# A change to a kernel

A Trainium2 kernel in raw Bass for eight cores. Each change is traced through the code before it is run; then its result is given, and at the end why.

## The inputs

From the reference program:

~~~python
kernel_name = 'mk_recurrent_d1_jaxref_1024_83c431'
def setup_inputs(seed: int = 0):
    np.random.seed(seed)
    _w = jnp.asarray
    def _L0_attn_setup():
        import jax, jax.numpy as jnp
        import numpy as np
        D_MODEL = 1024
        NHEAD = 16
        HEAD_DIM = D_MODEL // NHEAD
        WINDOW = 128
        BATCH = 2
        SEQ = 4096
        def _sliding_window_attention(q, k, v, window):
            B, H, S, D = q.shape
            W = window
            nc = S // W
            qc = q.reshape(B, H, nc, W, D)
            kb = k.reshape(B, H, nc, W, D)
            vb = v.reshape(B, H, nc, W, D)
            kprev = jnp.pad(kb, ((0, 0), (0, 0), (1, 0), (0, 0), (0, 0)))[:, :, :-1]
            vprev = jnp.pad(vb, ((0, 0), (0, 0), (1, 0), (0, 0), (0, 0)))[:, :, :-1]
            k2 = jnp.concatenate([kprev, kb], axis=3)
            v2 = jnp.concatenate([vprev, vb], axis=3)
            scores = jnp.einsum('bhcid,bhcjd->bhcij', qc, k2) / jnp.sqrt(jnp.asarray(D, dtype=q.dtype))
            i = jnp.arange(W)[:, None]
            j = jnp.arange(2 * W)[None, :]
            band = (j >= i + 1) & (j <= i + W)
            c = jnp.arange(nc)[:, None, None]
            valid = band[None] & ((c > 0) | (j[None] >= W))
            neg_inf = jnp.asarray(-jnp.inf, dtype=scores.dtype)
            scores = jnp.where(valid[None, None], scores, neg_inf)
            attn = jax.nn.softmax(scores, axis=-1)
            out = jnp.einsum('bhcij,bhcjd->bhcid', attn, v2)
            return out.reshape(B, H, S, D)
        key = jax.random.key(seed)
        kx, kq, kk, kv, ko = jax.random.split(key, 5)
        scale = 0.02
        return {'x': jax.random.normal(kx, (BATCH, SEQ, D_MODEL), dtype=jnp.float32), 'Wq': jax.random.normal(kq, (D_MODEL, D_MODEL), dtype=jnp.float32) * scale, 'Wk': jax.random.normal(kk, (D_MODEL, D_MODEL), dtype=jnp.float32) * scale, 'Wv': jax.random.normal(kv, (D_MODEL, D_MODEL), dtype=jnp.float32) * scale, 'Wo': jax.random.normal(ko, (D_MODEL, D_MODEL), dtype=jnp.float32) * scale}
    _L0_attn_in = _L0_attn_setup()
    def _L0_ffn_setup():
        import jax, jax.numpy as jnp
        import numpy as np
        INT8_MAX = 127.0
        def _absmax_scale(x, axes):
            amax = jnp.max(jnp.abs(x), axis=axes, keepdims=True)
            return jnp.maximum(amax, 1e-12) / INT8_MAX
        key = jax.random.key(seed)
        k1, k2 = jax.random.split(key)
        lhs = jax.random.normal(k1, (4, 8192, 1024), dtype=jnp.float32)
        rhs = jax.random.normal(k2, (1024, 1024), dtype=jnp.float32)
        return {'lhs': lhs, 'rhs': rhs}
    _L0_ffn_in = _L0_ffn_setup()
    _d = {
        "L0_attn_x": _L0_attn_in["x"],
        "L0_attn_Wq": _L0_attn_in["Wq"],
        "L0_attn_Wk": _L0_attn_in["Wk"],
        "L0_attn_Wv": _L0_attn_in["Wv"],
        "L0_attn_Wo": _L0_attn_in["Wo"],
        "L0_ffn_rhs": _L0_ffn_in["rhs"],
    }
    _x0 = _d["L0_attn_x"]
    _d["L0_attn_x"] = jax.random.normal(jax.random.fold_in(jax.random.key(seed), 1), (16, 2048, 1024), dtype=_x0.dtype)
    del _x0
    return _d
~~~

## The kernel

This version passes the check below. Parts that the changes do not touch are left out, as marked.

~~~python
import numpy as np
import ml_dtypes
import concourse.bass as bass
import concourse.mybir as mybir
from concourse.bass_utils import run_bass_kernel_spmd
from contextlib import ExitStack
F32 = mybir.dt.float32
BF16 = mybir.dt.bfloat16
AF = mybir.ActivationFunctionType
ALU = mybir.AluOpType
AX = mybir.AxisListType
MAGIC = 12582912.0
NC = 32
NSEQ = 16
D = 1024
VW = 16 * 65
XS, XR, QLR, VR, NSM = 4, 3, 6, 6, 6
MEAN, VAR, VE, Y0, YT, RSTD, AMAX, MX, LSH, REC, SQN, BNS = 0, 1, 2, 3, 4, 5, 6, 7, 8, 9, 10, 12
SMW = 24
C_MAGIC, C_NHALF, C_RST, C_RAM, C_RSC, C_RS = 144, 146, 148, 156, 164, 176
NPRE, NTL = 6, 4
class Tokens:
    def __init__(self, named=None):
        self.count = {}
        self.named = named if named is not None else {}
        self.emit = named is not None
    def add(self, sem, n, tag):
        c = self.count.get(sem, 0) + n
        self.count[sem] = c
        if tag is not None:
            self.named[(sem, tag)] = c
def halves(k, *idx):
    return [(k, i, h) for i in idx for h in range(2)]
def slot_gaps(c):
    s = c // 2
    x = [("KQ"[c % 2 == 0], s + 1, g) for g in range(4)]
    v, f, o = halves("V", c + 2), halves("F", c), halves("O", c - 1)
    if c == 0:
        return [[g] + halves("TR", i) for i, g in enumerate(halves("V", 4, 5))]
    if c == 1:
        return [halves("TR", 4, 5), halves("TR", 6, 7) + halves("F", 0)[:1], halves("F", 0, 1)[1:3], f[1:]]
    if c == 2:
        o0 = halves("O", 0)
        return [x[:2], x[2:] + o0[:1], o0[1:] + o[:1], o[1:] + f]
    if c == 3:
        return [x[:2], x[2:], f[:1], f[1:] + o]
    if c == NC - 2:
        return [f[:1], f[1:], o[:1], o[1:]]
    if c == NC - 1:
        return [f[:1], f[1:], o[:1] + [("TA", c, 0)], o[1:] + [("TA", c, 1)]]
    return [x[:2], x[2:] + v[:1], v[1:] + f[:1], f[1:] + o]
def pe_order():
    one = lambda gs: [("G", [g], range(8)) for g in gs]
    ks = lambda k, s: [(k, s, g) for g in range(4)]
    out = one(halves("TX", 0, 1))
    out += [("G", ks("Q", 0), range(5))] + one(halves("TX", 2)) + [("G", ks("Q", 0), range(5, 7))]
    out += one(halves("TX", 3)) + [("G", ks("Q", 0), range(7, 8))]
    out += one(ks("Q", 1)) + one(halves("TL", 0))
    out += [("G", ks("K", 0), range(8))]
    out += one(ks("K", 1)) + one(halves("TL", 1, 2))
    out += [("G", halves("V", 0, 1), range(8))] + one(halves("TX", 4) + halves("V", 2))
    out += one(halves("TX", 5) + halves("TL", 3) + halves("V", 3))
    for c in range(NC):
        for b, gap in enumerate(slot_gaps(c)):
            out.append(("S", c, b))
            if b:
                out.append(("A", c, b - 1))
            elif c:
                out.append(("A", c - 1, 3))
            out += one(gap)
    last = halves("O", NC - 1)
    out += [("A", NC - 1, 3)] + one([("TA", NC - 1, 2)])
    out += [("G", [g], range(6)) for g in last] + one([("TA", NC - 1, 3)])
    out += [("G", [g], range(6, 8)) for g in last]
    return out
def evacuator(g):
    k, i, h = g
    if k in ("TX", "TL", "TR"):
        return "av"[h == 0]
    return "v" if k in "FO" else "a"
def build():
    nc = bass.Bass("TRN2", target_bir_lowering=False)
    dram = lambda n, shp, dt, k="ExternalInput": nc.dram_tensor(n, shp, dt, kind=k).ap()
    x_h = dram("x", [NC * 128, D], F32)
    w_hs = [dram(n, [D, D], F32) for n in ("wqt", "wkt", "wvt", "wot")]
    rhst_h = dram("rhst", [D, D], F32)
    mask_h = dram("mask", [128, 256], BF16)
    ident_h = dram("ident", [128, 128], BF16)
    rs_h = dram("rs_scratch", [D], F32, "Internal")
    y_h = dram("y", [NC * 128, D], F32, "ExternalOutput")
    order = pe_order()
    groups = list(dict.fromkeys(g for o in order if o[0] == "G" for g in o[1]))
    early = [g for g in groups if g[0] in ("TX", "TL")]
    bank, before = {}, {}
    for r, gs in enumerate(([g for g in groups if g not in early], early)):
        for i, g in enumerate(gs):
            bank[g] = 4 * r + i % 4
            if i >= 4:
                before[g] = gs[i - 4]
    with ExitStack() as es:
        sb = lambda n, cols, dt: es.enter_context(nc.sbuf_tensor(n, [128, cols], dt))
# ... lines 102 to 104 left out
        xr = [sb(f"xr{i}", 1024, F32) for i in range(XR)]
# ... lines 106 to 113 left out
        ao = [sb(f"ao{i}", 1024, BF16) for i in range(2)]
        aot = [sb(f"aot{i}", 1024, BF16) for i in range(2)]
        zb, tb = sb("zz", 1024, F32), sb("tt", 1024, F32)
        zz, tt = [[t[:, h * 512:(h + 1) * 512] for h in range(2)] for t in (zb, tb)]
        gg = [sb(f"gg{i}", 1024, F32) for i in range(2)]
        rsb = sb("rsb", 1024, F32)
        mask = sb("mask_s", 256, BF16)
        ident = sb("ident_s", 128, BF16)
        sm = sb("sm", 192, F32)
        ps = lambda n, cols: es.enter_context(nc.psum_tensor(n, [128, cols], F32))
        pj = [ps(f"pj{i}", 512) for i in range(4)]
        psc = ps("psc", 1024)
        pav = [ps(f"pav{i}", 512) for i in range(2)]
        banks = [p[:] for p in pj + pav] + [psc[:, 0:512], psc[:, 512:1024]]
        names = ["t", "a", "v", "p", "lm", "li", "rsw", "rsr", "stl"]
        names += [f"w{w}{k}" for w in "qkvo" for k in range(8)]
        names += [f"lx{i}" for i in range(XS)] + [f"lr{i}" for i in range(XR)] + [f"st{i}" for i in range(XR)]
        names += [f"{n}{i}" for n in ("txn", "tql", "tao") for i in range(2)]
        names += [f"rh{i}" for i in range(7)]
        S = {n: es.enter_context(nc.semaphore("s_" + n)) for n in names}
        nc.const_aps.register(F32, MAGIC, sm[:, C_MAGIC:C_MAGIC + 1])
        block = es.enter_context(nc.Block())
        tok = [Tokens()]
        def op(fn, sem=None, tag=None, n=1):
            if tok[0].emit:
                i = fn()
                if sem is not None:
                    i.then_inc(S[sem], n)
            if sem is not None:
                tok[0].add(sem, n, tag)
        def need(eng, sem, tag):
            if tok[0].emit:
                eng.wait_ge(S[sem], tok[0].named[(sem, tag)])
        def landed(eng, sem, nth):
            if tok[0].emit:
                eng.wait_ge(S[sem], 16 * (nth + 1))
        def own(eng, sem):
            if tok[0].emit:
                eng.wait_ge(S[sem], tok[0].count[sem])
        def col(c, k, n=1):
            b = (c % NSM) * SMW + k
            return sm[:, b:b + n]
        def view(t, off, *dims):
            return bass.AP(t, off, [[t.shape[1], 128]] + [list(d) for d in dims])
        stage = [xr[0], xr[1], xr[2], gg[0], gg[1], zb, tb]
        rst_bf = [aot[0], aot[1], ao[1]]
        def emptied(eng, g):
            need(eng, evacuator(g), ("ev",) + g)
        def load_x(sync, c):
            if c >= XS:
                need(sync, "v", ("ql", c - XS))
            op(lambda: sync.dma_start(xs[c % XS][:], x_h[c * 128:(c + 1) * 128, :]), f"lx{c % XS}", c, 16)
        def load_xr(sync, c):
            if c >= XR:
                landed(sync, f"st{c % XR}", c // XR - 1)
            elif c < 3:
                need(sync, "v", ("rcast", 7))
            op(lambda: sync.dma_start(xr[c % XR][:], x_h[c * 128:(c + 1) * 128, :]), f"lr{c % XR}", c, 16)
        def t_xn(sync, c):
            need(sync, "v", ("xn", c))
            sp = c // 2 - 2
            need(sync, "t", ("V", 2 * sp + 1, 1))
            need(sync, "t", ("K", sp, 3))
            o = view(xnt[(c // 2) % 2], (c % 2) * 128, (256, 8), (1, 128))
            op(lambda: sync.dma_start_transpose(o, view(xnr[c % 2], 0, (128, 8), (1, 128))), f"txn{c % 2}", c, 16)
        def t_ql(sync, c):
            need(sync, "v", ("ql", c))
            if c >= QLR:
                need(sync, "t", ("F", c - QLR, 1))
            op(lambda: sync.dma_start_transpose(view(qlt[c % QLR], 0, (128, 8), (1, 128)),
                                                view(qlr[c % 2], 0, (128, 8), (1, 128))), f"tql{c % 2}", c, 16)
        def t_ao(sync, c):
            need(sync, "v", ("norm", c, 3))
            need(sync, "t", ("O", c - 2, 1) if c >= 2 else ("TR", 6 + c, 1))
            op(lambda: sync.dma_start_transpose(view(aot[c % 2], 0, (128, 8), (1, 128)),
                                                view(ao[c % 2], 0, (128, 8), (1, 128))), f"tao{c % 2}", c, 16)
        def store(sync, c):
            need(sync, "p", ("add", c, 1))
            op(lambda: sync.dma_start(y_h[c * 128:(c + 1) * 128, :], xr[c % XR][:]), f"st{c % XR}", c, 16)
        def store_last(sync):
            c = NC - 1
            for h, sem in enumerate((f"st{c % XR}", "stl")):
                need(sync, "pv"[h], ("add", c, h))
                op(lambda h=h: sync.dma_start(y_h[c * 128:(c + 1) * 128, h * 512:(h + 1) * 512],
                                              xr[c % XR][:, h * 512:(h + 1) * 512]), sem, c, 16)
        def load_rh(sync, i):
            if i >= 7:
                need(sync, "v", ("rcast", i - 7))
            op(lambda: sync.dma_start(stage[i % 7][:], rhst_h[i * 128:(i + 1) * 128, :]), f"rh{i % 7}", i, 16)
        def load_rs(sync):
            need(sync, "v", ("rsc", 6))
            op(lambda: sync.dma_start(bass.AP(rs_h.tensor, 0, [[1, 128], [128, 8]]), sm[:, C_RST:C_RST + 8],
                                       allow_slow_non_contiguous=True), "rsw", 0, 16)
            landed(sync, "rsw", 0)
            op(lambda: sync.dma_start(rsb[:], bass.AP(rs_h.tensor, 0, [[0, 128], [1, 1024]])), "rsr", 0, 16)
        def emit_sync(sync):
            for c in range(6):
                load_x(sync, c)
            landed(sync, "wv4", 0)
            for i in range(8):
                load_rh(sync, i)
            t_ql(sync, 4)
            t_ql(sync, 5)
            load_x(sync, 6)
            load_rs(sync)
            for c in range(NC):
                if c:
                    t_ao(sync, c - 1)
                if 2 <= c < NC - 5:
                    load_x(sync, c + 5)
                if c:
                    load_xr(sync, c - 1)
                if c >= 2:
                    store(sync, c - 2)
                if 2 <= c < NC - 4:
                    t_xn(sync, c + 4)
                    t_ql(sync, c + 4)
            load_xr(sync, NC - 1)
            store(sync, NC - 2)
            store_last(sync)
            for i in range(XR):
                landed(sync, f"st{i}", (NC - 1 - i) // XR)
            landed(sync, "stl", 0)
        def bn(v, c):
            landed(v, f"lx{c % XS}", c // XS)
            for h in range(2):
                op(lambda h=h: v.bn_stats(col(c, BNS + 6 * h, 6), xs[c % XS][:, h * 512:(h + 1) * 512]), "v")
            own(v, "v")
            op(lambda: v.bn_aggr(col(c, MEAN, 2), col(c, BNS, 12)), "v", ("bn", c))
        def ev_t(eng, g):
            k, i, h = g
            need(eng, "t", g)
            if k == "TX":
                if i >= 4:
                    need(eng, "t", ("V", 2 * (i // 2 - 2) + 1, 1))
                dst = view(xnt[(i // 2) % 2], (i % 2) * 128 + h * 1024, (256, 4), (1, 128))
            elif k == "TL":
                dst = view(qlt[i % QLR], h * 512, (128, 4), (1, 128))
            elif k == "TR":
                dst = view(qrhs, i * 128 + h * 4096, (1024, 4), (1, 128))
            else:
                dst = view(aot[i % 2], h * 256, (128, 2), (1, 128))
            n = 256 if k == "TA" else 512
            src = banks[bank[g]][:, 0:n // 2].bitcast(BF16).rearrange("p (k t) -> p k t", t=128)
            if evacuator(g) == "v":
                op(lambda: eng.tensor_copy(dst, src), "v", ("ev",) + g)
            else:
                op(lambda: eng.copy(dst, src), "a", ("ev",) + g)
        def xn(v, c):
            need(v, "p", ("rstd", c))
            if 2 <= c < NPRE + 2:
                need(v, "t", ("TX", c - 2, 1))
            elif c >= 2:
                landed(v, f"txn{c % 2}", (c - 2 - NPRE) // 2)
            op(lambda: v.tensor_scalar(xnr[c % 2][:], xs[c % XS][:], col(c, MEAN), col(c, RSTD),
                                       ALU.subtract, ALU.mult), "v", ("xn", c))
        def amax(v, c):
            need(v, "a", ("cen", c))
            op(lambda: v.reduce_max(col(c, AMAX), xs[c % XS][:], AX.X, apply_absolute_value=True), "v")
            need(v, "p", ("rstd", c))
            own(v, "v")
            op(lambda: v.tensor_scalar(col(c, MX), col(c, AMAX), col(c, RSTD), 1e-12, ALU.mult, ALU.max), "v")
            own(v, "v")
            op(lambda: v.reciprocal(col(c, REC), col(c, MX)), "v")
            op(lambda: v.tensor_scalar_mul(col(c, LSH), col(c, MX), 0.5 / 127.0), "v", ("lsh", c))
            own(v, "v")
            op(lambda: v.tensor_scalar(col(c, SQN), col(c, REC), -127.0, col(c, RSTD), ALU.mult, ALU.mult),
               "v", ("sq", c))
        def ql(v, c):
            need(v, "a", ("qp", c))
            if 2 <= c < NTL + 2:
                need(v, "t", ("TL", c - 2, 1))
            elif c >= 2:
                landed(v, f"tql{c % 2}", (c - 2 - NTL) // 2)
            op(lambda: v.tensor_scalar(qlr[c % 2][:], xs[c % XS][:], -MAGIC, None, ALU.add), "v", ("ql", c))
# ... lines 289 to 300 left out
        def norm(v, c, b):
            need(v, "t", ("A", c, b))
            if b == 0:
                if c >= 2:
                    landed(v, f"tao{c % 2}", c // 2 - 1)
                elif c == 1:
                    need(v, "t", ("TR", 5, 1))
            p = pav[b % 2]
            rc = sm[:, C_RS + 4 * (b % 2):C_RS + 4 * (b % 2) + 4]
            op(lambda: v.reciprocal(rc, view(p, 64, (66, 4))), "v")
            own(v, "v")
            op(lambda: v.tensor_tensor(view(ao[c % 2], b * 256, (64, 4), (1, 64)), view(p, 0, (66, 4), (1, 64)),
                                       bass.AP(sm, C_RS + 4 * (b % 2), [[192, 128], [1, 4], [0, 64]]), ALU.mult),
               "v", ("norm", c, b))
        def zev(v, c, h):
            need(v, "t", ("F", c, h))
            if c == 0:
                landed(v, "rsr", 0)
                need(v, "v", ("rcast", 7))
            else:
                need(v, "v", ("g", c - 1, h))
            op(lambda: v.scalar_tensor_tensor(zz[h], banks[bank["F", c, h]], col(c, LSH),
                                              rsb[:, h * 512:(h + 1) * 512], ALU.mult, ALU.mult),
               "v", ("ev", "F", c, h))
        def gate(v, c, h):
            need(v, "a", ("tanh", c, h))
            g = gg[c % 2][:, h * 512:(h + 1) * 512]
            op(lambda: v.scalar_tensor_tensor(g, g, 1.0, zz[h], ALU.add, ALU.mult), "v", ("g", c, h))
        def t1(v, c, h):
            need(v, "t", ("O", c, h))
            need(v, "v", ("g", c, h))
            if c:
                need(v, "p", ("add", c - 1, h))
            op(lambda: v.tensor_tensor(tt[h], banks[bank["O", c, h]], gg[c % 2][:, h * 512:(h + 1) * 512],
                                       ALU.mult), "v", ("ev", "O", c, h))
        def add_last(v):
            c = NC - 1
            landed(v, f"lr{c % XR}", c // XR)
            own(v, "v")
            r = xr[c % XR][:, 512:1024]
            op(lambda: v.tensor_tensor(r, tt[1], r, ALU.add), "v", ("add", c, 1))
        def rabs(v, i):
            landed(v, f"rh{i % 7}", i // 7)
            op(lambda: v.reduce_max(sm[:, C_RAM + i:C_RAM + i + 1], stage[i % 7][:], AX.X,
                                    apply_absolute_value=True), "v")
        def rscale(v, i):
            ram, rsc, rst = [sm[:, o + i:o + i + 2] for o in (C_RAM, C_RSC, C_RST)]
            own(v, "v")
            op(lambda: v.tensor_scalar(ram, ram, 1e-12, None, ALU.max), "v")
            own(v, "v")
            op(lambda: v.reciprocal(rsc, ram), "v")
            op(lambda: v.tensor_scalar_mul(rst, ram, 1.0 / 127.0), "v")
            own(v, "v")
            op(lambda: v.tensor_scalar_mul(rsc, rsc, 127.0), "v", ("rsc", i))
        def rcast(v, i):
            need(v, "a", ("rq", i))
            if i >= 3:
                need(v, "t", ("TR", i - 3, 1))
            op(lambda: v.tensor_scalar(rst_bf[i % 3][:], stage[i % 7][:], -MAGIC, None, ALU.add),
               "v", ("rcast", i))
        def evac_v(v, g):
            k, i, h = g
            if k == "F":
                zev(v, i, h)
            elif k == "O":
                t1(v, i, h)
            elif evacuator(g) == "v":
                ev_t(v, g)
        def emit_vector(v):
            op(lambda: v.memset(sm[:, C_MAGIC:C_MAGIC + 1], MAGIC), "v")
            op(lambda: v.memset(sm[:, C_NHALF:C_NHALF + 1], -0.5), "v", ("const", 0))
            for i in range(VR):
                op(lambda i=i: v.memset(view(vv[i], 64, (65, 16)), 1.0), "v", ("ones", i))
            bn(v, 0)
            bn(v, 1)
            xn(v, 0)
            xn(v, 1)
            evac_v(v, ("TX", 0, 0))
            evac_v(v, ("TX", 1, 0))
            bn(v, 2)
            amax(v, 0)
            xn(v, 2)
            bn(v, 3)
            amax(v, 1)
            xn(v, 3)
            evac_v(v, ("TX", 2, 0))
            evac_v(v, ("TX", 3, 0))
            ql(v, 0)
            amax(v, 2)
            ql(v, 1)
            amax(v, 3)
            evac_v(v, ("TL", 0, 0))
            ql(v, 2)
            bn(v, 4)
            bn(v, 5)
            xn(v, 4)
            xn(v, 5)
            amax(v, 4)
            amax(v, 5)
            evac_v(v, ("TL", 1, 0))
            evac_v(v, ("TL", 2, 0))
            ql(v, 3)
            ql(v, 4)
            rabs(v, 0)
            evac_v(v, ("TX", 4, 0))
            rabs(v, 1)
            rscale(v, 0)
            evac_v(v, ("TX", 5, 0))
            evac_v(v, ("TL", 3, 0))
            ql(v, 5)
            rabs(v, 2)
            rcast(v, 0)
            rabs(v, 3)
            rcast(v, 1)
            rscale(v, 2)
            extra = {(0, 0): [(rcast, 2)], (0, 1): [(rabs, 4), (rabs, 5), (rscale, 4), (rcast, 3)],
                     (0, 2): [(rabs, 6), (rcast, 4)], (0, 3): [(rabs, 7), (rscale, 6), (rcast, 5)],
                     (1, 0): [(rcast, 6), (evac_v, ("TR", 4, 0)), (rcast, 7)]}
            held, gates = None, []
            for c in range(NC):
                ln = 2 <= c < NC - 4
                for b, gap in enumerate(slot_gaps(c)):
# ... lines 423 to 439 left out
                    if ln and b == 1:
                        xn(v, c + 4)
                        amax(v, c + 4)
                    if ln and b == 2:
                        ql(v, c + 4)
                    todo = [g for g in gap if evacuator(g) == "v" and g != ("TR", 4, 0)]
                    if b == 3:
                        held = todo.pop()
                    for g in todo:
                        evac_v(v, g)
                        if g[0] == "F":
                            gates.append(g[1:])
# ... lines 452 to 455 left out
            add_last(v)
        def cen(a, c):
            need(a, "v", ("bn", c))
            need(a, "v", ("xn", c))
            op(lambda: a.activation(xs[c % XS][:], xs[c % XS][:], AF.Identity, scale=-1.0, bias=col(c, MEAN)),
               "a", ("cen", c))
        def qp(a, c):
            need(a, "v", ("sq", c))
            op(lambda: a.activation(xs[c % XS][:], xs[c % XS][:], AF.Copy, scale=col(c, SQN), bias=MAGIC),
               "a", ("qp", c))
        def rq(a, i):
            need(a, "v", ("rsc", i - i % 2))
            st = stage[i % 7]
            op(lambda: a.activation(st[:], st[:], AF.Copy, scale=sm[:, C_RSC + i:C_RSC + i + 1], bias=MAGIC),
               "a", ("rq", i))
        def ev_qk(a, k, s, g):
            need(a, "t", (k, s, g))
            dst = (qt if k == "Q" else kt)[s % 2]
            op(lambda: a.copy(dst[:, g * 512:(g + 1) * 512], banks[bank[k, s, g]]), "a", ("ev", k, s, g))
        def ev_v(a, c, h):
            need(a, "t", ("V", c, h))
            if h == 0 and c < VR:
                need(a, "v", ("ones", c))
            op(lambda: a.copy(view(vv[c % VR], h * 8 * 65, (65, 8), (1, 64)),
                              view(pj[bank["V", c, h]], 0, (64, 8), (1, 64))), "a", ("ev", "V", c, h))
        def ex(a, c, b):
            need(a, "t", ("S", c, b))
            if c:
                need(a, "t", ("A", c - 1, b))
            if c % NSEQ:
                o, i = ee[b][:], psc[:]
            else:
                o, i = view(ee[b], 128, (256, 4), (1, 128)), view(psc, 128, (256, 4), (1, 128))
            op(lambda: a.activation(o, i, AF.Exp, scale=0.125), "a", ("exp", c, b))
        def th(a, c, h):
            need(a, "v", ("ev", "F", c, h))
            if c >= 2:
                need(a, "v", ("ev", "O", c - 2, h))
            op(lambda: a.activation(gg[c % 2][:, h * 512:(h + 1) * 512], zz[h][:], AF.Tanh), "a", ("tanh", c, h))
        def evac_a(a, g):
            k, i, h = g
            if k in ("Q", "K"):
                ev_qk(a, *g)
            elif k == "V":
                ev_v(a, i, h)
            elif evacuator(g) == "a":
                ev_t(a, g)
        def emit_scalar(a):
            op(lambda: a.dma_start(ident[:], ident_h[:]), "li", 0, 16)
            op(lambda: a.dma_start(mask[:], mask_h[:]), "lm", 0, 16)
            op(lambda: a.preload_act_table(AF.Exp))
            need(a, "v", ("const", 0))
            evac_a(a, ("TX", 0, 1))
            cen(a, 0)
            evac_a(a, ("TX", 1, 1))
            cen(a, 1)
            qp(a, 0)
            cen(a, 2)
            evac_a(a, ("TX", 2, 1))
            qp(a, 1)
            cen(a, 3)
            evac_a(a, ("TX", 3, 1))
            for g in range(4):
                ev_qk(a, "Q", 0, g)
            qp(a, 2)
            qp(a, 3)
            for g in range(4):
                ev_qk(a, "Q", 1, g)
            evac_a(a, ("TL", 0, 1))
            cen(a, 4)
            cen(a, 5)
            for g in range(4):
                ev_qk(a, "K", 0, g)
            qp(a, 4)
            qp(a, 5)
            for g in range(4):
                ev_qk(a, "K", 1, g)
            for i in (1, 2):
                evac_a(a, ("TL", i, 1))
            for g in halves("V", 0, 1):
                evac_a(a, g)
            for g in [("TX", 4, 1)] + halves("V", 2) + [("TX", 5, 1), ("TL", 3, 1)]:
                evac_a(a, g)
            rq(a, 0)
            rq(a, 1)
            evac_a(a, ("V", 3, 0))
            rq(a, 2)
            evac_a(a, ("V", 3, 1))
            rq(a, 3)
            extra = {(0, 1): [4, 5], (0, 3): [6, 7]}
            tanhs = []
            for c in range(NC):
                ln = 2 <= c < NC - 4
                for b, gap in enumerate(slot_gaps(c)):
                    ex(a, c, b)
                    for g in tanhs:
                        th(a, *g)
                    if ln and b == 1:
                        cen(a, c + 4)
                    if ln and b == 2:
                        qp(a, c + 4)
                    for i in extra.get((c, b), []):
                        rq(a, i)
                    for g in gap:
                        evac_a(a, g)
                    tanhs = [g[1:] for g in gap if g[0] == "F"]
            for b in (2, 3):
                evac_a(a, ("TA", NC - 1, b))
        def group_steps(t, g):
            k, i, j = g
            p = banks[bank[g]]
            if k[0] == "T":
                src = {"TX": xnr, "TL": qlr, "TA": ao}.get(k)
                src, n = (src[i % 2], 4 if k != "TA" else 2) if src else (rst_bf[i % 3], 4)
                o = p[:, 0:n * 64].bitcast(BF16)
                yield [(lambda m=m: t.transpose(o[:, m * 128:(m + 1) * 128],
                                                src[:, (j * n + m) * 128:(j * n + m + 1) * 128], ident[:]))
                       for m in range(n)]
            elif k in "QK":
                w = wq if k == "Q" else wk
                for kc in range(8):
                    yield [(lambda kc=kc, m=m: t.matmul(
                        p[:, m * 256:(m + 1) * 256],
                        w[:, kc * 1024 + (2 * j + m) * 128:kc * 1024 + (2 * j + m + 1) * 128],
                        xnt[i % 2][:, kc * 256:(kc + 1) * 256],
                        start=(kc == 0 and m == 0), stop=(kc == 7), skip_group_check=True)) for m in range(2)]
            else:
                src, off, step, w = {"V": (xnt[(i // 2) % 2], (i % 2) * 128, 256, wv), "F": (qlt[i % QLR], 0, 128, qrhs),
                                     "O": (aot[i % 2], 0, 128, wo)}[k]
                for kc in range(8):
                    yield [lambda kc=kc: t.matmul(p[:], src[:, off + kc * step:off + kc * step + 128],
                                                  w[:, kc * 1024 + j * 512:kc * 1024 + (j + 1) * 512],
                                                  start=(kc == 0), stop=(kc == 7))]
        def pe_ready(t, g):
# ... lines 590 to 592 left out
            if k == "TX" and j == 0:
                if i == 0:
                    landed(t, "li", 0)
                need(t, "v", ("xn", i))
            if k == "TL" and j == 0:
                need(t, "v", ("ql", i))
            if k == "TR" and j == 0:
                need(t, "v", ("rcast", i))
            if k == "TA":
                need(t, "v", ("norm", i, j))
            chunks = [2 * i, 2 * i + 1] if k in "QK" else [i] if k == "V" else []
            for c in chunks if j == 0 else []:
                if c < NPRE:
                    for h in range(2):
# ... lines 607 to 617 left out
            if k == "O" and j == 0:
# ... lines 619 to 622 left out
                if i == 0:
                    for kc in range(8):
                        landed(t, f"wo{kc}", 0)
        def pe_groups(t, gs, ks):
            for g in gs:
                if ks[0] == 0:
# ... lines 629 to 692 left out
        def emit_tensor(t):
            for o in order:
                if o[0] == "G":
                    pe_groups(t, o[1], o[2])
                elif o[0] == "S":
                    pe_scores(t, o[1], o[2])
                else:
                    pe_av(t, o[1], o[2])
        def rstd(p, c):
            need(p, "v", ("bn", c))
            if c == 0:
                need(p, "v", ("const", 0))
            nh = sm[:, C_NHALF:C_NHALF + 1]
            op(lambda: p.tensor_scalar(col(c, VE), col(c, VAR), 1e-5, 1.0, ALU.add, ALU.mult), "p")
            own(p, "p")
            op(lambda: p.tensor_tensor(col(c, Y0), col(c, VE), nh, ALU.pow), "p")
            own(p, "p")
            op(lambda: p.tensor_tensor(col(c, YT), col(c, Y0), col(c, VE), ALU.mult), "p")
            own(p, "p")
            op(lambda: p.tensor_tensor(col(c, YT), col(c, YT), col(c, Y0), ALU.mult), "p")
            own(p, "p")
            op(lambda: p.tensor_scalar(col(c, YT), col(c, YT), -0.5, 1.5, ALU.mult, ALU.add), "p")
            own(p, "p")
            op(lambda: p.tensor_tensor(col(c, RSTD), col(c, YT), col(c, Y0), ALU.mult), "p", ("rstd", c))
        def add(p, c, h):
            need(p, "v", ("ev", "O", c, h))
            if h == 0:
                landed(p, f"lr{c % XR}", c // XR)
            r = xr[c % XR][:, h * 512:(h + 1) * 512]
            op(lambda: p.tensor_tensor(r, tt[h], r, ALU.add), "p", ("add", c, h))
        def load_w(p, w):
            t, src = (wq, wk, wv, wo)[w], w_hs[w]
            for kc in range(8):
                op(lambda kc=kc: p.dma_start(t[:, kc * 1024:(kc + 1) * 1024], src[kc * 128:(kc + 1) * 128, :]),
                   f"w{'qkvo'[w]}{kc}", 0, 16)
        def emit_gpsimd(p):
            for w in range(3):
                load_w(p, w)
                rstd(p, 2 * w)
                rstd(p, 2 * w + 1)
            landed(p, "rh4", 0)
            load_w(p, 3)
            held = None
            for c in range(2, NC):
                for b, gap in enumerate(slot_gaps(c)):
                    todo = [held] if held else []
                    held = None
                    for g in gap:
                        if g[0] == "O":
                            todo.append(g)
                    if b == 3 and gap[-1] == todo[-1]:
                        held = todo.pop()
                    if b == 0 and c < NC - 4:
                        for g in todo:
                            add(p, *g[1:])
                        rstd(p, c + 4)
                        todo = []
                    for g in todo:
                        add(p, *g[1:])
            if held:
                add(p, *held[1:])
            add(p, NC - 1, 0)
# ... lines 755 to 759 left out
        def _(sync):
            emit_sync(sync)
        @block.vector
        def _(vector):
            emit_vector(vector)
        @block.scalar
        def _(scalar):
            emit_scalar(scalar)
        @block.tensor
        def _(tensor):
            emit_tensor(tensor)
        @block.gpsimd
        def _(gpsimd):
            emit_gpsimd(gpsimd)
    return nc
_NC_CACHE = [None]
# ... lines 776 to 794 left out
~~~

## The check

Each version is built for the chip and then run in the instruction-level simulator with its race detector on. The run must end, and the outputs must be finite and agree with the reference within bounds. A version can fail by a data race, a semaphore race, a deadlock, NaN or inf, wrong values, a read of memory that it has not written, or a refusal by the build. The simulator fills memory that was never written with NaN and refuses most reads of bytes that still belong to an earlier tile.

## Change 1, to the kernel above

~~~diff
--- before.py
+++ after.py
@@ -35,10 +35,9 @@
     s = c // 2
     x = [("KQ"[c % 2 == 0], s + 1, g) for g in range(4)]
     v, f, o = halves("V", c + 2), halves("F", c), halves("O", c - 1)
-    if c == 0:
-        return [[g] + halves("TR", i) for i, g in enumerate(halves("V", 4, 5))]
-    if c == 1:
-        return [halves("TR", 4, 5), halves("TR", 6, 7) + halves("F", 0)[:1], halves("F", 0, 1)[1:3], f[1:]]
+    if c < 2:
+        v = halves("V", c + 4)
+        return [v[:1], [], v[1:], []]
     if c == 2:
         o0 = halves("O", 0)
         return [x[:2], x[2:] + o0[:1], o0[1:] + o[:1], o[1:] + f]
@@ -55,11 +54,13 @@
     out = one(halves("TX", 0, 1))
     out += [("G", ks("Q", 0), range(5))] + one(halves("TX", 2)) + [("G", ks("Q", 0), range(5, 7))]
     out += one(halves("TX", 3)) + [("G", ks("Q", 0), range(7, 8))]
-    out += one(ks("Q", 1)) + one(halves("TL", 0))
-    out += [("G", ks("K", 0), range(8))]
-    out += one(ks("K", 1)) + one(halves("TL", 1, 2))
-    out += [("G", halves("V", 0, 1), range(8))] + one(halves("TX", 4) + halves("V", 2))
-    out += one(halves("TX", 5) + halves("TL", 3) + halves("V", 3))
+    out += one(ks("Q", 1)) + one(halves("TL", 0, 1))
+    out += [("G", ks("K", 0), range(8))] + one(halves("TL", 2))
+    out += one(ks("K", 1)) + one(halves("TL", 3))
+    for h in range(2):
+        out += one(halves("TR", *range(4 * h, 4 * h + 4)) + [("RS", 0, h), ("F", 0, h), ("F", 1, h)])
+    out += [("G", halves("V", 0, 1), range(8))]
+    out += one(halves("TX", 4) + halves("V", 2) + halves("TX", 5) + halves("V", 3))
     for c in range(NC):
         for b, gap in enumerate(slot_gaps(c)):
             out.append(("S", c, b))
@@ -86,11 +87,10 @@
     rhst_h = dram("rhst", [D, D], F32)
     mask_h = dram("mask", [128, 256], BF16)
     ident_h = dram("ident", [128, 128], BF16)
-    rs_h = dram("rs_scratch", [D], F32, "Internal")
     y_h = dram("y", [NC * 128, D], F32, "ExternalOutput")
     order = pe_order()
     groups = list(dict.fromkeys(g for o in order if o[0] == "G" for g in o[1]))
-    early = [g for g in groups if g[0] in ("TX", "TL")]
+    early = [g for g in groups if g[0] in ("TX", "TL", "TR", "RS")]
     bank, before = {}, {}
     for r, gs in enumerate(([g for g in groups if g not in early], early)):
         for i, g in enumerate(gs):
@@ -118,6 +118,7 @@
         gg = [sb(f"gg{i}", 1024, F32) for i in range(2)]
         rsb = sb("rsb", 1024, F32)
         mask = sb("mask_s", 256, BF16)
+        ones = sb("ones_s", 128, F32)
         ident = sb("ident_s", 128, BF16)
         sm = sb("sm", 192, F32)
         ps = lambda n, cols: es.enter_context(nc.psum_tensor(n, [128, cols], F32))
@@ -125,7 +126,7 @@
         psc = ps("psc", 1024)
         pav = [ps(f"pav{i}", 512) for i in range(2)]
         banks = [p[:] for p in pj + pav] + [psc[:, 0:512], psc[:, 512:1024]]
-        names = ["t", "a", "v", "p", "lm", "li", "rsw", "rsr", "stl"]
+        names = ["t", "a", "v", "p", "lm", "li", "stl"]
         names += [f"w{w}{k}" for w in "qkvo" for k in range(8)]
         names += [f"lx{i}" for i in range(XS)] + [f"lr{i}" for i in range(XR)] + [f"st{i}" for i in range(XR)]
         names += [f"{n}{i}" for n in ("txn", "tql", "tao") for i in range(2)]
@@ -155,8 +156,8 @@
             return sm[:, b:b + n]
         def view(t, off, *dims):
             return bass.AP(t, off, [[t.shape[1], 128]] + [list(d) for d in dims])
-        stage = [xr[0], xr[1], xr[2], gg[0], gg[1], zb, tb]
-        rst_bf = [aot[0], aot[1], ao[1]]
+        stage = [gg[0], gg[1], zb, tb, xr[0], xr[1], xr[2], tb]
+        rst_bf = [aot[0], aot[1], ao[0], ao[1]]
         def emptied(eng, g):
             need(eng, evacuator(g), ("ev",) + g)
         def load_x(sync, c):
@@ -167,7 +168,7 @@
             if c >= XR:
                 landed(sync, f"st{c % XR}", c // XR - 1)
             elif c < 3:
-                need(sync, "v", ("rcast", 7))
+                need(sync, "p", ("rcast", 7))
             op(lambda: sync.dma_start(xr[c % XR][:], x_h[c * 128:(c + 1) * 128, :]), f"lr{c % XR}", c, 16)
         def t_xn(sync, c):
             need(sync, "v", ("xn", c))
@@ -184,7 +185,7 @@
                                                 view(qlr[c % 2], 0, (128, 8), (1, 128))), f"tql{c % 2}", c, 16)
         def t_ao(sync, c):
             need(sync, "v", ("norm", c, 3))
-            need(sync, "t", ("O", c - 2, 1) if c >= 2 else ("TR", 6 + c, 1))
+            need(sync, "t", ("O", c - 2, 1) if c >= 2 else ("TR", 4 + c, 1))
             op(lambda: sync.dma_start_transpose(view(aot[c % 2], 0, (128, 8), (1, 128)),
                                                 view(ao[c % 2], 0, (128, 8), (1, 128))), f"tao{c % 2}", c, 16)
         def store(sync, c):
@@ -197,25 +198,17 @@
                 op(lambda h=h: sync.dma_start(y_h[c * 128:(c + 1) * 128, h * 512:(h + 1) * 512],
                                               xr[c % XR][:, h * 512:(h + 1) * 512]), sem, c, 16)
         def load_rh(sync, i):
-            if i >= 7:
-                need(sync, "v", ("rcast", i - 7))
-            op(lambda: sync.dma_start(stage[i % 7][:], rhst_h[i * 128:(i + 1) * 128, :]), f"rh{i % 7}", i, 16)
-        def load_rs(sync):
-            need(sync, "v", ("rsc", 6))
-            op(lambda: sync.dma_start(bass.AP(rs_h.tensor, 0, [[1, 128], [128, 8]]), sm[:, C_RST:C_RST + 8],
-                                       allow_slow_non_contiguous=True), "rsw", 0, 16)
-            landed(sync, "rsw", 0)
-            op(lambda: sync.dma_start(rsb[:], bass.AP(rs_h.tensor, 0, [[0, 128], [1, 1024]])), "rsr", 0, 16)
+            if i == 7:
+                need(sync, "p", ("rcast", 3))
+            op(lambda: sync.dma_start(stage[i][:], rhst_h[i * 128:(i + 1) * 128, :]), f"rh{i % 7}", i, 16)
         def emit_sync(sync):
-            for c in range(6):
+            for c in range(4):
                 load_x(sync, c)
-            landed(sync, "wv4", 0)
+            landed(sync, "wk5", 0)
             for i in range(8):
                 load_rh(sync, i)
-            t_ql(sync, 4)
-            t_ql(sync, 5)
-            load_x(sync, 6)
-            load_rs(sync)
+            for c in range(4, 7):
+                load_x(sync, c)
             for c in range(NC):
                 if c:
                     t_ao(sync, c - 1)
@@ -227,6 +220,7 @@
                     store(sync, c - 2)
                 if 2 <= c < NC - 4:
                     t_xn(sync, c + 4)
+                if c < NC - 4:
                     t_ql(sync, c + 4)
             load_xr(sync, NC - 1)
             store(sync, NC - 2)
@@ -303,8 +297,6 @@
             if b == 0:
                 if c >= 2:
                     landed(v, f"tao{c % 2}", c // 2 - 1)
-                elif c == 1:
-                    need(v, "t", ("TR", 5, 1))
             p = pav[b % 2]
             rc = sm[:, C_RS + 4 * (b % 2):C_RS + 4 * (b % 2) + 4]
             op(lambda: v.reciprocal(rc, view(p, 64, (66, 4))), "v")
@@ -315,8 +307,8 @@
         def zev(v, c, h):
             need(v, "t", ("F", c, h))
             if c == 0:
-                landed(v, "rsr", 0)
-                need(v, "v", ("rcast", 7))
+                emptied(v, ("RS", 0, h))
+                need(v, "p", ("rcast", 3))
             else:
                 need(v, "v", ("g", c - 1, h))
             op(lambda: v.scalar_tensor_tensor(zz[h], banks[bank["F", c, h]], col(c, LSH),
@@ -329,8 +321,7 @@
         def t1(v, c, h):
             need(v, "t", ("O", c, h))
             need(v, "v", ("g", c, h))
-            if c:
-                need(v, "p", ("add", c - 1, h))
+            need(v, "p", ("add", c - 1, h) if c else ("rcast", 7))
             op(lambda: v.tensor_tensor(tt[h], banks[bank["O", c, h]], gg[c % 2][:, h * 512:(h + 1) * 512],
                                        ALU.mult), "v", ("ev", "O", c, h))
         def add_last(v):
@@ -341,7 +332,7 @@
             op(lambda: v.tensor_tensor(r, tt[1], r, ALU.add), "v", ("add", c, 1))
         def rabs(v, i):
             landed(v, f"rh{i % 7}", i // 7)
-            op(lambda: v.reduce_max(sm[:, C_RAM + i:C_RAM + i + 1], stage[i % 7][:], AX.X,
+            op(lambda: v.reduce_max(sm[:, C_RAM + i:C_RAM + i + 1], stage[i][:], AX.X,
                                     apply_absolute_value=True), "v")
         def rscale(v, i):
             ram, rsc, rst = [sm[:, o + i:o + i + 2] for o in (C_RAM, C_RSC, C_RST)]
@@ -352,12 +343,13 @@
             op(lambda: v.tensor_scalar_mul(rst, ram, 1.0 / 127.0), "v")
             own(v, "v")
             op(lambda: v.tensor_scalar_mul(rsc, rsc, 127.0), "v", ("rsc", i))
-        def rcast(v, i):
-            need(v, "a", ("rq", i))
-            if i >= 3:
-                need(v, "t", ("TR", i - 3, 1))
-            op(lambda: v.tensor_scalar(rst_bf[i % 3][:], stage[i % 7][:], -MAGIC, None, ALU.add),
-               "v", ("rcast", i))
+        def rdiag(v, h):
+            need(v, "v", ("rsc", 4 * h + 2))
+            if h == 0:
+                landed(v, "li", 0)
+            op(lambda: v.tensor_tensor(view(rsb, h * 512, (128, 4), (1, 128)), view(ident, 0, (0, 4), (1, 128)),
+                                       bass.AP(sm, C_RST + 4 * h, [[192, 128], [1, 4], [0, 128]]), ALU.mult),
+               "v", ("rdiag", h))
         def evac_v(v, g):
             k, i, h = g
             if k == "F":
@@ -369,6 +361,7 @@
         def emit_vector(v):
             op(lambda: v.memset(sm[:, C_MAGIC:C_MAGIC + 1], MAGIC), "v")
             op(lambda: v.memset(sm[:, C_NHALF:C_NHALF + 1], -0.5), "v", ("const", 0))
+            op(lambda: v.memset(ones[:], 1.0), "v", ("const", 1))
             for i in range(VR):
                 op(lambda i=i: v.memset(view(vv[i], 64, (65, 16)), 1.0), "v", ("ones", i))
             bn(v, 0)
@@ -378,44 +371,60 @@
             evac_v(v, ("TX", 0, 0))
             evac_v(v, ("TX", 1, 0))
             bn(v, 2)
+            bn(v, 3)
+            xn(v, 2)
+            xn(v, 3)
             amax(v, 0)
-            xn(v, 2)
-            bn(v, 3)
-            amax(v, 1)
-            xn(v, 3)
             evac_v(v, ("TX", 2, 0))
             evac_v(v, ("TX", 3, 0))
             ql(v, 0)
+            amax(v, 1)
+            ql(v, 1)
             amax(v, 2)
-            ql(v, 1)
-            amax(v, 3)
             evac_v(v, ("TL", 0, 0))
             ql(v, 2)
-            bn(v, 4)
-            bn(v, 5)
-            xn(v, 4)
-            xn(v, 5)
-            amax(v, 4)
-            amax(v, 5)
+            amax(v, 3)
             evac_v(v, ("TL", 1, 0))
+            ql(v, 3)
             evac_v(v, ("TL", 2, 0))
-            ql(v, 3)
-            ql(v, 4)
             rabs(v, 0)
-            evac_v(v, ("TX", 4, 0))
             rabs(v, 1)
             rscale(v, 0)
+            evac_v(v, ("TL", 3, 0))
+            rabs(v, 2)
+            rabs(v, 3)
+            rscale(v, 2)
+            rdiag(v, 0)
+            evac_v(v, ("TR", 0, 0))
+            evac_v(v, ("TR", 1, 0))
+            rabs(v, 4)
+            evac_v(v, ("TR", 2, 0))
+            rabs(v, 5)
+            rscale(v, 4)
+            evac_v(v, ("TR", 3, 0))
+            rabs(v, 6)
+            zev(v, 0, 0)
+            rabs(v, 7)
+            rscale(v, 6)
+            rdiag(v, 1)
+            gate(v, 0, 0)
+            zev(v, 1, 0)
+            evac_v(v, ("TR", 4, 0))
+            evac_v(v, ("TR", 5, 0))
+            gate(v, 1, 0)
+            evac_v(v, ("TR", 6, 0))
+            evac_v(v, ("TR", 7, 0))
+            bn(v, 4)
+            zev(v, 0, 1)
+            xn(v, 4)
+            gate(v, 0, 1)
+            zev(v, 1, 1)
+            bn(v, 5)
+            xn(v, 5)
+            gate(v, 1, 1)
+            evac_v(v, ("TX", 4, 0))
             evac_v(v, ("TX", 5, 0))
-            evac_v(v, ("TL", 3, 0))
-            ql(v, 5)
-            rabs(v, 2)
-            rcast(v, 0)
-            rabs(v, 3)
-            rcast(v, 1)
-            rscale(v, 2)
-            extra = {(0, 0): [(rcast, 2)], (0, 1): [(rabs, 4), (rabs, 5), (rscale, 4), (rcast, 3)],
-                     (0, 2): [(rabs, 6), (rcast, 4)], (0, 3): [(rabs, 7), (rscale, 6), (rcast, 5)],
-                     (1, 0): [(rcast, 6), (evac_v, ("TR", 4, 0)), (rcast, 7)]}
+            extra = {(0, 1): [(amax, 4)], (0, 3): [(ql, 4)], (1, 1): [(amax, 5)], (1, 3): [(ql, 5)]}
             held, gates = None, []
             for c in range(NC):
                 ln = 2 <= c < NC - 4
@@ -442,8 +451,8 @@
                         amax(v, c + 4)
                     if ln and b == 2:
                         ql(v, c + 4)
-                    todo = [g for g in gap if evacuator(g) == "v" and g != ("TR", 4, 0)]
-                    if b == 3:
+                    todo = [g for g in gap if evacuator(g) == "v"]
+                    if b == 3 and todo:
                         held = todo.pop()
                     for g in todo:
                         evac_v(v, g)
@@ -465,7 +474,7 @@
                "a", ("qp", c))
         def rq(a, i):
             need(a, "v", ("rsc", i - i % 2))
-            st = stage[i % 7]
+            st = stage[i]
             op(lambda: a.activation(st[:], st[:], AF.Copy, scale=sm[:, C_RSC + i:C_RSC + i + 1], bias=MAGIC),
                "a", ("rq", i))
         def ev_qk(a, k, s, g):
@@ -498,6 +507,9 @@
                 ev_qk(a, *g)
             elif k == "V":
                 ev_v(a, i, h)
+            elif k == "RS":
+                need(a, "t", g)
+                op(lambda: a.copy(rsb[:, h * 512:(h + 1) * 512], banks[bank[g]]), "a", ("ev",) + g)
             elif evacuator(g) == "a":
                 ev_t(a, g)
         def emit_scalar(a):
@@ -509,40 +521,52 @@
             cen(a, 0)
             evac_a(a, ("TX", 1, 1))
             cen(a, 1)
+            cen(a, 2)
             qp(a, 0)
-            cen(a, 2)
+            cen(a, 3)
             evac_a(a, ("TX", 2, 1))
             qp(a, 1)
-            cen(a, 3)
             evac_a(a, ("TX", 3, 1))
             for g in range(4):
                 ev_qk(a, "Q", 0, g)
             qp(a, 2)
-            qp(a, 3)
             for g in range(4):
                 ev_qk(a, "Q", 1, g)
             evac_a(a, ("TL", 0, 1))
-            cen(a, 4)
-            cen(a, 5)
+            qp(a, 3)
+            evac_a(a, ("TL", 1, 1))
             for g in range(4):
                 ev_qk(a, "K", 0, g)
-            qp(a, 4)
-            qp(a, 5)
+            evac_a(a, ("TL", 2, 1))
             for g in range(4):
                 ev_qk(a, "K", 1, g)
-            for i in (1, 2):
-                evac_a(a, ("TL", i, 1))
-            for g in halves("V", 0, 1):
-                evac_a(a, g)
-            for g in [("TX", 4, 1)] + halves("V", 2) + [("TX", 5, 1), ("TL", 3, 1)]:
-                evac_a(a, g)
             rq(a, 0)
             rq(a, 1)
-            evac_a(a, ("V", 3, 0))
+            evac_a(a, ("TL", 3, 1))
             rq(a, 2)
-            evac_a(a, ("V", 3, 1))
             rq(a, 3)
-            extra = {(0, 1): [4, 5], (0, 3): [6, 7]}
+            for i in range(3):
+                evac_a(a, ("TR", i, 1))
+            rq(a, 4)
+            evac_a(a, ("TR", 3, 1))
+            evac_a(a, ("RS", 0, 0))
+            rq(a, 5)
+            th(a, 0, 0)
+            rq(a, 6)
+            rq(a, 7)
+            th(a, 1, 0)
+            for i in range(4, 8):
+                evac_a(a, ("TR", i, 1))
+            evac_a(a, ("RS", 0, 1))
+            th(a, 0, 1)
+            cen(a, 4)
+            th(a, 1, 1)
+            cen(a, 5)
+            for g in halves("V", 0, 1) + [("TX", 4, 1)] + halves("V", 2) + [("TX", 5, 1)]:
+                evac_a(a, g)
+            for g in halves("V", 3):
+                evac_a(a, g)
+            extra = {(0, 2): 4, (1, 2): 5}
             tanhs = []
             for c in range(NC):
                 ln = 2 <= c < NC - 4
@@ -554,8 +578,8 @@
                         cen(a, c + 4)
                     if ln and b == 2:
                         qp(a, c + 4)
-                    for i in extra.get((c, b), []):
-                        rq(a, i)
+                    if (c, b) in extra:
+                        qp(a, extra[c, b])
                     for g in gap:
                         evac_a(a, g)
                     tanhs = [g[1:] for g in gap if g[0] == "F"]
@@ -564,9 +588,11 @@
         def group_steps(t, g):
             k, i, j = g
             p = banks[bank[g]]
-            if k[0] == "T":
+            if k == "RS":
+                yield [lambda: t.matmul(p, ones[:], rsb[:, j * 512:(j + 1) * 512], start=True, stop=True)]
+            elif k[0] == "T":
                 src = {"TX": xnr, "TL": qlr, "TA": ao}.get(k)
-                src, n = (src[i % 2], 4 if k != "TA" else 2) if src else (rst_bf[i % 3], 4)
+                src, n = (src[i % 2], 4 if k != "TA" else 2) if src else (rst_bf[i % 4], 4)
                 o = p[:, 0:n * 64].bitcast(BF16)
                 yield [(lambda m=m: t.transpose(o[:, m * 128:(m + 1) * 128],
                                                 src[:, (j * n + m) * 128:(j * n + m + 1) * 128], ident[:]))
@@ -597,7 +623,9 @@
             if k == "TL" and j == 0:
                 need(t, "v", ("ql", i))
             if k == "TR" and j == 0:
-                need(t, "v", ("rcast", i))
+                need(t, "p", ("rcast", i))
+            if k == "RS":
+                need(t, "v", ("rdiag", j))
             if k == "TA":
                 need(t, "v", ("norm", i, j))
             chunks = [2 * i, 2 * i + 1] if k in "QK" else [i] if k == "V" else []
@@ -720,18 +748,37 @@
                 landed(p, f"lr{c % XR}", c // XR)
             r = xr[c % XR][:, h * 512:(h + 1) * 512]
             op(lambda: p.tensor_tensor(r, tt[h], r, ALU.add), "p", ("add", c, h))
-        def load_w(p, w):
+        def rcast(p, i):
+            need(p, "a", ("rq", i))
+            if i >= 4:
+                need(p, "t", ("TR", i - 4, 1))
+            op(lambda: p.tensor_scalar(rst_bf[i % 4][:], stage[i][:], -MAGIC, 1.0, ALU.add, ALU.mult),
+               "p", ("rcast", i))
+        def load_w(p, w, rows):
             t, src = (wq, wk, wv, wo)[w], w_hs[w]
-            for kc in range(8):
+            for kc in rows:
                 op(lambda kc=kc: p.dma_start(t[:, kc * 1024:(kc + 1) * 1024], src[kc * 128:(kc + 1) * 128, :]),
                    f"w{'qkvo'[w]}{kc}", 0, 16)
         def emit_gpsimd(p):
-            for w in range(3):
-                load_w(p, w)
-                rstd(p, 2 * w)
-                rstd(p, 2 * w + 1)
-            landed(p, "rh4", 0)
-            load_w(p, 3)
+            load_w(p, 0, range(4))
+            rstd(p, 0)
+            rstd(p, 1)
+            load_w(p, 0, range(4, 8))
+            load_w(p, 1, range(3))
+            rstd(p, 2)
+            rstd(p, 3)
+            load_w(p, 1, range(3, 8))
+            rcast(p, 0)
+            rcast(p, 1)
+            load_w(p, 2, range(4))
+            rcast(p, 2)
+            rcast(p, 3)
+            load_w(p, 2, range(4, 8))
+            for i in range(4, 8):
+                rcast(p, i)
+            rstd(p, 4)
+            rstd(p, 5)
+            load_w(p, 3, range(8))
             held = None
             for c in range(2, NC):
                 for b, gap in enumerate(slot_gaps(c)):
~~~

### Trace

1. The hunks, in the order of the diff.
 - `slot_gaps`: chunks 0 and 1 keep only V4 and V5; TR, F0 and F1 leave.
 - `pe_order`: TL1 to TL3 move earlier; two rounds of four TR, one RS, F(0,h), F(1,h) come before V0.
 - `early` gains TR and RS (banks 4 to 7); `rs_h` goes; `ones` [128,128] F32 is added; semaphores `rsw` and `rsr` go.
 - `stage` becomes gg0, gg1, zb, tb, xr0, xr1, xr2, tb; `rst_bf` becomes four buffers.
 - `load_xr`, `t_ao`, `load_rh`, `emit_sync`, `norm`, `zev`, `t1`: waits change.
 - `rcast` moves to GpSimd; `rdiag` is new; the vector, scalar and GpSimd prologues are reordered; RS gets a matmul and a copy.

2. PSUM banks. Early groups cycle over 4..7: TX0 4,5; TX1 6,7; TX2 4,5; TX3 6,7; TL0 4,5; TL1 6,7; TL2 4,5; TL3 6,7; TR0 to TR3 likewise; RS0 4; TR4 5,6; TR5 7,4; TR6 5,6; TR7 7,4; RS1 5; TX4 6,7; TX5 4,5. The others cycle 0..3: after K1, F00 0, F10 1, F01 2, F11 3, V0 0,1, V1 2,3. `ev_v` indexes `pj[bank[...]]`, and V stays below 4. `before` names the previous user, and `evacuator(("RS",0,h))` falls to "a", where `evac_a` tags `("ev",) + g`.

3. RS arithmetic. `rdiag` writes rsb[p, h*512+128k+t] = ident[p,t]*rst[p,4h+k]. The ones matmul sums over p, so every row holds rst[t,4h+k] at column (4h+k)*128+t. Row i*128+p of `rhst` left its maximum in column i at partition p, so this is the vector that the DRAM bounce used to broadcast. Output is [128,512] fp32, one bank, with `start=True`.

4. Are the operands written before the read? `ones` is memset on Vector long before `rdiag`, and PE's `need(t, "v", ("rdiag", j))` is a later count on the same semaphore. `ident` is covered by `landed(v, "li", 0)`. The rst columns precede the `rsc` increment that `rdiag` awaits. The copy into `rsb` follows `need(a, "t", g)`, so PE's read is done; `zev(0,h)` waits `emptied(v, ("RS",0,h))`. That closes the replacement for `rsr`.

5. Staging buffers. Load 7 overwrites tb (stage 3) behind `need(sync, "p", ("rcast", 3))`. It shares rh0 with load 0, whose wait on 16 is passed by `rabs(0)`, upstream of rcast 3 through rq 3 and rsc 2; no early increment can meet it. First `zev` writes zb and first `th` writes gg: rcast 0..2 precede via `need(v, "p", ("rcast", 3))`, with `th` behind `("ev","F",c,h)`. xr0..xr2 reload after rcast 7. tb is first rewritten by `t1(0,h)`, behind `("rcast", 7)`.

6. Cast buffers. rcast 4..7 wait TR(i-4,1). `t_ao(0)` writes aot0, last read by TR4; `t_ao(1)` writes aot1, last read by TR5: `("TR", 4 + c, 1)` fits. ao0 and ao1 were read by TR6 and TR7. The removed `norm` wait is replaced by `need(v, "t", ("A", c, b))`: the Trainium skill's TensorE page says matmuls complete in program order, and A(0,0) is issued after all TR.

7. Is rcast legal on GpSimd? It reads and writes SBUF with two immediates, the form `rstd` uses. Adding -MAGIC yields integers up to 127, exact in bf16; the multiplication by 1.0 changes nothing.

8. Could the first prologue cross-wait? Vector: bn2, bn3, xn2, xn3, amax0. Scalar's cen2 and cen3 get xn2 and xn3; qp0 gets sq0 after xn3. qp1 needs amax1, which follows TX2, TX3 and ql0; PE's TX3 needs bank 7 emptied of TX(1,1), done by Scalar earlier. qp2 needs amax2, after ql1; qp3 needs amax3, after ql2, which needs TL(0,1). Q1 evacuations precede qp3 on Scalar. No cycle closes there.

9. The TR part. Scalar takes TR0..TR2, then rq4, needing rsc 4; Vector reaches `rscale(4)` after TR(2,0), which needs rcast 2 only. RS00 needs bank 4 free of TR(2,0). Scalar's th(0,0) needs zev(0,0), which Vector issues after TR(3,0) and rabs 6. rq6 and rq7 need rsc 6: rabs 7 needs load 7, behind rcast 3. Vector's gate(0,0), zev(1,0) match th(0,0), th(1,0). TR5's second half takes bank 4 after RS00's copy; RS01 takes bank 5 after TR(6,0). Each wait points to earlier work.

10. F early. `qrhs` columns j*512.. come from TR 4j..4j+3 (dst offset `i*128`), so F(0,0) has its data after four TR. The F waits in `pe_ready` are partly left out, so whether they are per half cannot be settled; nothing printed contradicts it.

11. Tail. bn4 needs load_x(4), behind load 7 and ql0. rstd4 follows rcast 7, which needs rq7 and TR(3,1); then xn4, cen4, xn5, cen5 follow in matching order around zev(1,1) and th(1,1). V1's bank 3 waits F11's evacuation, issued by Vector before TX4. wv rows are loaded between casts that do not need them; wo follows rstd5.

12. Chunks 4 and 5. amax4 at (0,1), qp4 at (0,2), ql4 at (0,3); the same for 5. `t_ql(c+4)` now runs from c=0 for chunks 4..31, each once, so tql0 gets nth 0 from chunk 4, as `ql(6)` expects. V4 and V5 sit in slots 0 and 1; slots 2 and 3 omit V, slot 4 has V6. Empty gaps are met by `if b == 3 and todo`, and `held` stays None until chunk 2.

13. Handover of psc to scores: TX4 is now the last early user of banks 6 and 7, where TL3 was. `pe_scores` is left out; its guard cannot be judged. Space grows by 512 bytes per partition, the `ones` buffer.

14. Weighing: every printed reuse has its wait and no cycle was found. The riskiest new access is the in-place `rsb` rebuild, closed by `emptied(v, ("RS", 0, h))`. Residual doubt lies in the unseen F and score waits. The forecast is a pass.

Verdict before the run: it passes the check (chance of passing: 80 in 100).

### Result

The version passed the check. It also gave the right result on a Trainium2 chip.

## Why change 1 passed

A near version deadlocked:

~~~text
DeadlockException: Deadlock detected!
simulate(): machine quiescent with 5 timeline(s) still parked — deadlock:
  Core 0: DVE waits for ACT, ACT waits for DVE.
  Core 0: DVE is stuck at I-745 (EventSemaphore, just before kernel.py:294): s_a (Sem101) is 64 and must be >= 68. ACT I-2821 (Activation, kernel.py:473) would add 1, but comes 1 instruction after I-2820, where ACT is stuck; 415 more instructions would add to it.
  Core 0: ACT is stuck at I-2820 (EventSemaphore, just before kernel.py:473): s_v (Sem102) is 109 and must be >= 118. DVE I-747 (TensorTensor, kernel.py:294) would add 1, but comes 2 instructions after I-745, where DVE is stuck; 840 more instructions would add to it.
[cut]
~~~

From that version to this one:

~~~diff
--- before.py
+++ after.py
@@ -565,8 +565,7 @@
             for g in halves("V", 0, 1) + [("TX", 4, 1)] + halves("V", 2) + [("TX", 5, 1)]:
                 evac_a(a, g)
-            qp(a, 4)
             for g in halves("V", 3):
                 evac_a(a, g)
-            extra = {(1, 1): 5}
+            extra = {(0, 2): 4, (1, 2): 5}
             tanhs = []
             for c in range(NC):
~~~

The place most easily broken is the moved work for chunk 4. Vector issues `amax(4)` from its `extra` at `(0, 1)`, and `qp` waits for it: `need(a, "v", ("sq", c))`. This version issues `qp(a, 4)` from `extra = {(0, 2): 4, (1, 2): 5}`, after `ex(a, 0, 2)`, so Scalar has already supplied the exponentials of slots 0 to 2.

The near version put `qp(a, 4)` in the prologue, before the V3 copies and every `ex`. The counts agree. ACT stands at I-2820 with `s_a` at 64, and DVE needs 68: `qp(4)`, two V3 copies and `ex(0, 0)` are exactly those four increments. ACT needs `s_v` 118 and has 109; `amax(4)` ends with five increments up to `sq`, so four earlier ones must also come from Vector, which is parked. DVE's stuck place lies in left-out lines; by the count it likely waits for the exp of chunk 0, slot 0.

The rule comes from the code and the message: each queue stops at its waits, so a Scalar wait for later Vector work must not precede the Scalar result that Vector needs to get there. The near version's `extra = {(1, 1): 5}` was never reached; its effect alone is not run.

The trace in hindsight. Step 12 decided it: "amax4 at (0,1), qp4 at (0,2), ql4 at (0,3)" is the order that avoids the cycle, though the step did not run the two queues against each other, and step 14 named the `rsb` rebuild as the riskiest access instead.

Step 9 is false in "needs rcast 2 only": TR(2,0) also stands behind TR0 and TR1 on PE, hence rcast 0 and 1, and `before` gives it bank 4 after TR(0,0). All of these come earlier, so its conclusion survives.

Steps 10 and 13 rested on left-out F and score waits; the pass settles both for the simulator, and the chip run gave the right result. Step 12 also leaned on the partly printed slot loop.

To carry over. When work is moved between prologue and slot loop on two engines that wait on each other, place each consumer's wait against the producer's slot and list what the producer itself awaits before that slot, counting semaphore increments.
